# A change to a kernel

A Trainium2 kernel in raw Bass. Each change is traced through the code before it is run; then its result is given, and at the end why.

## The inputs

From the reference program:

~~~python
kernel_name = 'mk_adaln_d1_jaxref_r8_2e1f4e'
~~~

The reference program's inputs, by name, type and shape:

~~~text
L0_attn_x: float32 [4, 1024, 128]
L0_attn_wq_w: float32 [128, 128]
L0_attn_wq_b: float32 [128]
L0_attn_wk_w: float32 [128, 128]
L0_attn_wk_b: float32 [128]
L0_attn_wv_w: float32 [128, 128]
L0_attn_wv_b: float32 [128]
L0_attn_wo_w: float32 [128, 128]
L0_attn_wo_b: float32 [128]
L0_ffn_wg: float32 [8, 128]
L0_ffn_w1: float32 [8, 256, 128]
L0_ffn_w3: float32 [8, 256, 128]
L0_ffn_w2: float32 [8, 128, 256]
L0_c: float32 [4, 128]
L0_wmod: float32 [128, 768]
~~~

## The kernel

This version passes the check below. Parts that the changes do not touch are left out, as marked.

~~~python
from contextlib import ExitStack
import numpy as np
import concourse.bass as bass
from concourse import mybir
F32 = mybir.dt.float32
F32R = mybir.dt.float32r
BF16 = mybir.dt.bfloat16
ALU = mybir.AluOpType
ACT = mybir.ActivationFunctionType
X = mybir.AxisListType.X
ds = bass.ds
P = 128
B, L, D = 4, 1024, 128
NH, HD = 16, 8
E, I = 8, 256
CH = 512
NCH = B * L // CH
NB = L // P
CB = CH // P
G = 4
UNITS = B * NH // G
NF = E * I // P
HR = P // G
SR = 3 * HD
ROWS = SR + 2
BUFS = 3
MASKED = -3.0e38
EPS = 1e-5
START = 1
SA, CA, GA, SB, CB_, GB = range(6)
RING = 3
B_SCORES, B_CTX, B_MAX, B_MISC = 0, 3, 4, 7
def key_steps():
    out = []
    for c in range(2):
        for kb in range(CB * (c + 1)):
            out.append((c, kb, max(0, kb - CB * c) * P))
    return out
KEYS = key_steps()
NQ = len(KEYS)
SLOTS = NQ * G
LEAD = 2 * G
CTX_EVAC = [G * (q + 2) for q in (CB - 1, NQ - 1)]
ACT_LEAD = CTX_EVAC[1] - SLOTS + 1
DIAGONAL = [q for q, (c, kb, _) in enumerate(KEYS) if kb >= CB * c]
def max_pieces():
    def heads_by(w):
        n = CH // w
        return [range(h, min(h + n, G)) for h in range(0, G, n)]
    out = []
    for qb in range(CB):
        w = (qb + 1) * P
        out += [(hs, qb, 0, w, 0) for hs in heads_by(w)]
    first = len(out)
    for qb in range(CB, NB):
        w = (qb - CB + 1) * P
        out += [(hs, qb, CH, w, 1) for hs in heads_by(w)] + [(hs, qb, 0, CH, 0) for hs in heads_by(CH)]
    return out, first
PIECES, FIRST_CHUNK_PIECES = max_pieces()
NP = len(PIECES)
NEG0_AT = FIRST_CHUNK_PIECES + 4
NEG0_READ_AT = NEG0_AT + 2
LAST_PIECE_BY = SLOTS - 8
NEG1_AT = SLOTS - 6
CTX0_AT = CTX_EVAC[0] - LEAD + 5
def pieces_before():
    time = []
    for n in range(LAST_PIECE_BY):
        score = CH - KEYS[(n + LEAD) % SLOTS // G][2]
        values = 4 * (CH - KEYS[n // G][2]) if n % G == 0 else 0
        time.append(score + values)
    cost = [64 + w * len(heads) for heads, _, _, w, _ in PIECES]
    m, spent, passed, out = 0, 0, 0, []
    for n in range(LAST_PIECE_BY):
        passed += time[n] / sum(time)
        while m < NP and spent < passed * sum(cost):
            spent += cost[m]
            m += 1
        out.append(m)
    return out[:-1] + [NP] * (SLOTS - LAST_PIECE_BY + 1)
BEFORE = pieces_before()
def build(nc, x, w_in5, cols_in, bv, wo, wgT, w1T, w3T, w2T, cT, wmod,
          rope, ident, mask_up, before, out):
    q_dram = nc.dram_tensor("q_split", (UNITS * G, ROWS, L), F32R, kind="Internal").ap()
    k_dram = nc.dram_tensor("k_split", (UNITS * G, SR, L), F32R, kind="Internal").ap()
    ew_dram = nc.dram_tensor("expert_w", (E, B * L), F32, kind="Internal").ap()
    with ExitStack() as ctx:
        def sb(name, shape, dt=F32, where=ctx):
            return where.enter_context(nc.sbuf_tensor(name, shape, dt))
        def sem(name):
            return ctx.enter_context(nc.semaphore(name))
        ps = ctx.enter_context(nc.psum_tensor("ps", [P, 8, CH], F32))
        x_sb = sb("x_sb", [P, B * NB, D])
        wo_sb, identf = sb("wo_sb", [P, D]), sb("identf", [P, P])
        identb = sb("identb", [P, P], BF16)
# ... lines 96 to 104 left out
        gb_chunk, gb_now = sb("gb_chunk", [P, B, 2]), sb("gb_now", [P, 1])
        power = sb("power", [P, NB])
        stats, moments = sb("stats", [P, NB, 6]), sb("moments", [P, NB, 2])
        var_eps, rstd = sb("var_eps", [P, NB]), sb("rstd", [P, NB])
        logits = sb("logits", [P, B * NB, E])
        v_all = sb("v_all", [P, UNITS, NB, G * HD])
        ctx_all = sb("ctx_all", [P, UNITS, NB, G * HD])
        def region(*tenants):
            out, sizes = {}, []
            for t in tenants:
                stack = ExitStack()
                sizes.append((sum(int(np.prod(s[1:])) * (2 if d == BF16 else 4) for _, s, d in t), t))
                for name, shape, dt in t:
                    out[name] = sb(name, shape, dt, stack)
                stack.close()
            most = max(s for s, _ in sizes)
            sb(f"region_{len(regions)}", [P, most // 4])
            regions.append(most)
            return out
# ... lines 124 to 127 left out
        q_s = [r1[f"q{k}"] for k in range(BUFS)]
# ... lines 129 to 145 left out
        rope_sb, w_proj, bv_sb, wmod_sb, mask_f, xn, h_t, rot1, rot2, qk_f, qk_hi, qk_lo = (
            r3[n] for n in ("rope_sb", "w_proj", "bv_sb", "wmod_sb", "mask_f", "xn", "h_t", "rot1", "rot2", "qk_f", "qk_hi", "qk_lo"))
        k_s = [r1["k0"], r1["k1"], r3["k2"]]
# ... lines 149 to 160 left out
        ew_t = sb("ew_t", [P, 2, P])
        names = """waited mask_set w_loaded c_loaded x_loaded silu_c_done mod_mm mod_chain mod_done const_set
            ln_stats ln_moments ln_eps rstd_ready mod_cur xn_ready xt_done h_ready v_proj qk_proj rope_read
            qkf_ready hi_ready lo_ready v_evac scratch_written rows_zeroed rows_set zeros_written k2_set
# ... lines 165 to 169 left out
        S = {n: sem(n) for n in names}
# ... lines 171 to 177 left out
        UNIT_DMAS, NEG_DMAS = 8, 4
        N_WEIGHT_DMAS = 9
        SPLIT_DMAS = 2 * 2 * 3
        def wait_alone(eng, semaphore, value):
            eng.wait_ge(semaphore, value)
            eng.sem_inc(S["waited"], 1)
        def norm_stats(dve, n0, done):
            for j in range(NB):
                last = nc.vector.bn_stats(stats[:, j, :], x_sb[:, ds(n0 + j, 1), :].rearrange("p a d -> p (a d)"))
            last.then_inc(S["ln_stats"], 1)
            wait_alone(dve, S["ln_stats"], done)
            for j in range(NB):
                last = nc.vector.bn_aggr(moments[:, j, :], stats[:, j, :])
            last.then_inc(S["ln_moments"], 1)
        def norm_rows(dve, n0, half, dst):
            for a in range(CB):
                j = CB * half + a
                last = nc.vector.tensor_scalar(
                    dst[:, half, a, :], x_sb[:, ds(n0 + j, 1), :].rearrange("p a d -> p (a d)"),
                    moments[:, j, 0:1], rstd[:, j:j + 1], ALU.subtract, ALU.mult)
            last.then_inc(S["xn_ready"], 1)
        def rstd_of(pool, done):
            wait_alone(pool, S["ln_moments"], done)
            nc.gpsimd.tensor_scalar(var_eps[:], moments[:, :, 1], EPS, None, ALU.add).then_inc(S["ln_eps"], 1)
            pool.wait_ge(S["ln_eps"], done)
            nc.gpsimd.tensor_tensor(rstd[:], var_eps[:], power[:], ALU.pow).then_inc(S["rstd_ready"], 1)
        from_start = [S[n] for n in """h_ready xt_done qk_proj qkf_ready lo_ready scratch_written v_evac
            rope_read ctx2_tp att_mm h2lo_ready logit_mm logit_read att_evac att_tp x2_ready ctx_tp
            ctx_finished ctx_evac y_evac o_ready""".split()] + neg_loaded + [out_written]
        @block.sync
        def _(sp):
            for semaphore in from_start:
                sp.sem_inc(semaphore, START)
            with sp.Fori(0, B) as b:
                sp.dma_start(x_sb[:, ds(b * NB, NB), :],
                             x_v[:, ds(b, 1)].rearrange("p a n d -> p (a n) d")).then_inc(S["x_loaded"], 16)
                wait_alone(sp, S["x_loaded"], 16 * b + 16)
            with sp.Fori(0, B) as b:
                for k in range(2):
                    cs = slice(k * CH, (k + 1) * CH)
                    for s in range(2):
                        n = 4 * b + (2 * k + s + 1)
                        dst = (q_dram, k_dram)[s][ds(NH * b, NH)]
                        sp.wait_ge(S["hi_ready"], n)
                        for slot in ((0, 1), (0, 2))[s]:
                            sp.dma_start(dst[:, HD * slot:HD * (slot + 1), cs].bitcast(F32), qk_hi[:, s, k, :].bitcast(F32)
                                         ).then_inc(S["scratch_written"], 16)
                        sp.wait_ge(S["lo_ready"], n + START)
                        slot = (2, 1)[s]
                        sp.dma_start(dst[:, HD * slot:HD * (slot + 1), cs].bitcast(F32), qk_lo[:, s, k, :].bitcast(F32)
                                     ).then_inc(S["scratch_written"], 16)
            sp.wait_ge(S["scratch_written"], 16 * SPLIT_DMAS * B + START)
            sp.wait_ge(S["zeros_written"], 16)
            def load_unit(w, k):
                sp.wait_ge(S["units_done"], w + 1)
                for h in range(G):
                    q_src = q_dram[ds(G * w + h, 1)].rearrange("a r t -> (a r) t")
                    k_src = k_dram[ds(G * w + h, 1)].rearrange("a r t -> (a r) t")
                    sp.dma_start(q_s[k][HR * h:HR * h + ROWS, :].bitcast(F32), q_src.bitcast(F32)
                                 ).then_inc(qk_loaded[k], 16)
                    sp.dma_start(k_s[k][HR * h:HR * h + SR, h, :].bitcast(F32), k_src.bitcast(F32)
                                 ).then_inc(qk_loaded[k], 16)
            def load_neg(u, k, c):
                sp.wait_ge(S["neg_evac"], 2 * u + (c + 1))
                for h in range(G):
                    sp.dma_start(q_s[k][HR * h + SR:HR * h + ROWS, c * CH:(c + 1) * CH].bitcast(F32),
                                 neg_t[2 * h:2 * h + 2, c, :].bitcast(F32)).then_inc(neg_loaded[c], 16)
            sp.wait_ge(S["rows_set"], 1)
            load_unit(0, 0)
            load_unit(1, 1)
            for n, src in enumerate((w1T, w3T, w2T)):
                sp.dma_start(w_in[:, n, :], src).then_inc(S["w_in_loaded"], 16)
            for c in range(2):
                load_neg(0, 0, c)
            sp.wait_ge(S["k2_set"], 1)
            LOOPED = (UNITS - 2) // BUFS
            with sp.Fori(0, LOOPED) as t:
                for k in range(BUFS):
                    load_unit(BUFS * t + (k + 2), (k + 2) % BUFS)
                    for c in range(2):
                        load_neg(BUFS * t + (k + 1), (k + 1) % BUFS, c)
            for u in range(BUFS * LOOPED, UNITS - 1):
                if u + 2 < UNITS:
                    load_unit(u + 2, (u + 2) % BUFS)
                for c in range(2):
                    load_neg(u + 1, (u + 1) % BUFS, c)
            sp.wait_ge(S["ewt_ready"], 1)
            for half in range(2):
                for n in range(NB * 2):
                    t0 = (half * 2 * NB + n) * P
                    sp.dma_start(ew_dram[:, t0:t0 + P], ew_t[n * E:(n + 1) * E, half, :]).then_inc(S["ew_written"], 16)
            sp.wait_ge(S["ew_written"], 16 * B * NB)
            sp.wait_ge(S["wlo_ready"], B)
            def load_wb(i, e):
                sp.dma_start(wb[:, e, :], ew_dram[e, ds(i * CH, CH)].partition_broadcast(P)).then_inc(wb_loaded[e], 16)
            def store(i):
                sp.wait_ge(S["o_ready"], i + 1 + START)
                sp.dma_start(out_v[:, ds(CB * i, CB), :], o_sb[:]).then_inc(out_written, 16)
            for e in range(E):
                load_wb(0, e)
            with sp.Fori(0, NCH - 1) as i:
                for e in range(E):
                    sp.wait_ge(S["gw_done"], NF * i + (2 * e + 2))
                    load_wb(i + 1, e)
                store(i)
            store(NCH - 1)
            sp.wait_ge(out_written, 16 * NCH + START)
        @block.gpsimd
        def _(pool):
            nc.gpsimd.memset(power[:], -0.5).then_inc(S["const_set"], 1)
            nc.gpsimd.memset(v_unit[:], 0.0).then_inc(S["const_set"], 1)
            pool.wait_ge(S["const_set"], 2)
            nc.gpsimd.memset(v_unit[:, :, :, :, HD:HD + 1], 1.0).then_inc(S["const_set"], 1)
            with pool.Fori(0, B) as b:
                rstd_of(pool, b + 1)
                for k in range(2):
                    for s in range(2):
                        n = 4 * b + (2 * k + s + 1)
                        pool.wait_ge(S["rope_read"], n + START)
                        pool.wait_ge(S["lo_ready"], 4 * b + START)
                        nc.gpsimd.tensor_tensor(qk_f[:, s, k, :], rot1[:, s, :], rot2[:, s, :], ALU.add
                                                ).then_inc(S["qkf_ready"], 1)
            def stage_v(w, k):
                pool.wait_ge(S["units_done"], w + 1)
                nc.gpsimd.tensor_copy(
                    v_unit[:, k, :, :, 0:HD],
                    v_all[:, ds(w, 1)].rearrange("p a n (h d) -> p (a n) h d", h=G)).then_inc(S["v_staged"], 1)
            def mask_diagonals(u, c):
                for q in DIAGONAL[CB * c:CB * (c + 1)]:
                    off = KEYS[q][2]
                    wait_alone(pool, S["score_banks_free"], SLOTS * u + (G * (q + 1) + RING))
                    tile = probs[:, q % BUFS, :, off:off + P]
                    nc.gpsimd.affine_select(out=tile, in_=tile, compare_op=ALU.is_ge, fill=0.0, base=0,
                                            pattern=[[0, G], [1, P]], channel_multiplier=-1
                                            ).then_inc(S["mask_done"], 1)
            pool.wait_ge(S["v_evac"], NCH + START)
            pool.wait_ge(S["const_set"], 3)
            stage_v(0, 0)
            with pool.Fori(0, (UNITS - 1) // BUFS) as t:
                for k in range(BUFS):
                    mask_diagonals(BUFS * t + k, 0)
                    stage_v(BUFS * t + (k + 1), (k + 1) % BUFS)
                    mask_diagonals(BUFS * t + k, 1)
            for c in range(2):
                mask_diagonals(UNITS - 1, c)
            pool.wait_ge(S["ctx_finished"], 2 * UNITS + START)
            pool.wait_ge(S["w_in_loaded"], 48)
            with pool.Fori(0, B) as b:
                for k in range(2):
                    pool.wait_ge(S["ctx2_tp"], 2 * b + START)
                    for g in range(NH // G):
                        last = nc.gpsimd.tensor_copy(
                            ctx_st[:, k, :, g * G * HD:(g + 1) * G * HD],
                            ctx_all[:, ds(4 * b + g, 1), CB * k:CB * (k + 1), :].rearrange("p a n d -> p (a n) d"))
                    last.then_inc(S["ctx_staged"], 1)
                rstd_of(pool, B + b + 1)
                for k in range(2):
                    pool.wait_ge(S["h2hi_ready"], 2 * b + (k + 1))
                    nc.gpsimd.tensor_tensor(h2_lo[:, ds((2 * b + k) * CH, CH)], h2_t[:, k, :],
                                            h2_hi[:, ds((2 * b + k) * CH, CH)].bitcast(F32), ALU.subtract
                                            ).then_inc(S["h2lo_ready"], 1)
                pool.wait_ge(S["whi_ready"], b + 1)
                for n, (hi, lo) in enumerate(((w1_hi, w1_lo), (w3_hi, w3_lo), (w2_hi, w2_lo))):
                    last = nc.gpsimd.tensor_tensor(lo[:, ds(b * CH, CH)], w_in[:, n, ds(b * CH, CH)],
                                                   hi[:, ds(b * CH, CH)].bitcast(F32), ALU.subtract)
                last.then_inc(S["wlo_ready"], 1)
            with pool.Fori(0, NCH) as i:
                for f in range(NF):
                    if f % 2 == 0:
                        pool.wait_ge(wb_loaded[f // 2], 16 * i + 16)
                    pool.wait_ge(S["g_done"], NF * i + (f + 1))
                    nc.gpsimd.tensor_tensor(gw_f[:, f % 4, :], g_f[:, f % 4, :], wb[:, f // 2, :], ALU.mult
                                            ).then_inc(S["gw_done"], 1)
        @block.scalar
        def _(act):
# ... lines 353 to 358 left out
            act.dma_start(beforej[:], before).then_inc(S["w_loaded"], 16)
            act.wait_ge(S["rows_zeroed"], 1)
            act.dma_start(q_dram[:, SR:ROWS, :].bitcast(F32),
                          k_s[0][0:UNITS * G, 0:2, :].bitcast(F32)).then_inc(S["zeros_written"], 16)
            act.sem_inc(S["score_banks_free"], RING)
            act.wait_ge(S["c_loaded"], 32)
            nc.scalar.activation(silu_c[:], c_sb[:], ACT.Silu).then_inc(S["silu_c_done"], 1)
            act.wait_ge(S["mod_done"], 1)
            with act.Fori(0, B) as b:
# ... lines 368 to 373 left out
                for k in range(2):
                    for s in range(2):
                        act.wait_ge(S["qkf_ready"], 4 * b + (2 * k + s + 1) + START)
                        act.wait_ge(S["scratch_written"], 16 * SPLIT_DMAS * b + START)
                        nc.scalar.activation(qk_hi[:, s, k, :], qk_f[:, s, k, :], ACT.Copy
                                             ).then_inc(S["hi_ready"], 1)
            def exp(u, n):
                q, h = divmod(n, G)
                off = KEYS[q][2]
                act.wait_ge(S["scores_ready"], SLOTS * u + (n + 1))
                if h == 0:
                    act.wait_ge(S["probs_given_back"], NQ * u + (q + 1))
                nc.scalar.activation(probs[:, q % BUFS, h, off:], ps[:, B_SCORES + n % RING, off:],
                                     ACT.Exp, scale=float(HD) ** -0.5).then_inc(S["score_banks_free"], 1)
            def evacuate_context(u, c):
                act.wait_ge(S["probs_given_back"], NQ * u + (BUFS + (CB, NQ)[c]))
                act.wait_ge(S["ctx_tp"], 2 * u + START)
                nc.scalar.activation(cat[:, c, :], ps[:, B_CTX, :], ACT.Copy).then_inc(S["ctx_evac"], 1)
            def unit(u, last=False):
                for n in range(ACT_LEAD, SLOTS + ACT_LEAD):
                    if n < SLOTS:
                        exp(u, n)
                    elif not last:
                        exp(u + 1, n - SLOTS)
                    if n in CTX_EVAC:
                        evacuate_context(u, CTX_EVAC.index(n))
# ... lines 400 to 407 left out
            with act.Fori(0, B) as b:
# ... lines 409 to 416 left out
                for k in range(2):
                    act.wait_ge(S["xt_done"], NCH + 2 * b + (k + 1) + START)
                    act.wait_ge(S["h2lo_ready"], 2 * b + START)
                    act.wait_ge(S["logit_mm"], 2 * b + START)
                    nc.scalar.activation(h2_t[:, k, :], ps[:, 6 + k, :], ACT.Identity, bias=mod_now2[:, SB:SB + 1],
                                         scale=mod_now2[:, CB_:CB_ + 1]).then_inc(S["h_ready"], 1)
                for k in range(2):
                    act.wait_ge(S["h_ready"], NCH + 2 * b + (k + 1) + START)
                    nc.scalar.activation(h2_hi[:, ds((2 * b + k) * CH, CH)], h2_t[:, k, :], ACT.Copy
                                         ).then_inc(S["h2hi_ready"], 1)
            act.wait_ge(S["lmax_sub"], 1)
            nc.scalar.activation(ew[:], ew[:], ACT.Exp).then_inc(S["ex_ready"], 1)
            def silu(i, f):
                act.wait_ge(S["h_banks"], NF * i + (f + 1))
                nc.scalar.activation(s_f[:, f % 4, :], ps[:, 2 * (f % 2), :], ACT.Silu).then_inc(S["silu_done"], 1)
            def keep_hi(i, f):
                act.wait_ge(S["gw_done"], NF * i + (f + 1))
                nc.scalar.activation(g_hi[:, f % 4, :], gw_f[:, f % 4, :], ACT.Copy).then_inc(S["ghi_done"], 1)
            def chunk(i, last=False):
                for f in range(NF):
                    if f + 1 < NF:
                        keep_hi(i, f + 1)
                    elif not last:
                        keep_hi(i + 1, 0)
                    if f + 3 < NF:
                        silu(i, f + 3)
                    elif not last:
                        silu(i + 1, f + 3 - NF)
            for f in range(3):
                silu(0, f)
            keep_hi(0, 0)
            with act.Fori(0, NCH - 1) as i:
                chunk(i)
            chunk(NCH - 1, last=True)
        @block.vector
        def _(dve):
            def own_rows(k):
                for h in range(G):
                    last = nc.vector.memset(k_s[k][HR * h:HR * (h + 1), h, :].bitcast(F32), 1.0)
                return last
            last = nc.vector.memset(k_s[0][:].bitcast(F32), 0.0).then_inc(S["rows_zeroed"], 1)
            nc.vector.memset(k_s[1][:].bitcast(F32), 0.0)
            for k in range(BUFS):
                last = nc.vector.memset(q_s[k][:].bitcast(F32), 0.0)
            last.then_inc(S["rows_zeroed"], 1)
            dve.wait_ge(S["rows_zeroed"], 2)
            dve.wait_ge(S["zeros_written"], 16)
            own_rows(0)
            own_rows(1).then_inc(S["rows_set"], 1)
            dve.wait_ge(S["mod_mm"], 1)
            nc.vector.tensor_copy(mod[:].rearrange("p s b -> p (s b)"), ps[:, 7, 0:6 * B]).then_inc(S["mod_chain"], 1)
            dve.wait_ge(S["mod_chain"], 1)
            for slot in (CA, CB_):
                nc.vector.tensor_scalar(mod[:, slot, :], mod[:, slot, :], 1.0, None, ALU.add)
            n = 1
            for slot in (GA, GB):
                nc.vector.tensor_scalar(gate_sign[:], mod[:, slot, :], 0.0, 2.0, ALU.is_ge, ALU.mult)
                nc.vector.scalar_tensor_tensor(gate_abs[:], mod[:, slot, :], -1.0, mod[:, slot, :], ALU.mult, ALU.max
                                               ).then_inc(S["mod_chain"], 1)
                n += 1
                dve.wait_ge(S["mod_chain"], n)
                nc.vector.tensor_scalar(gate_abs[:], gate_abs[:], 0.25, None, ALU.max).then_inc(S["mod_chain"], 1)
                n += 1
                dve.wait_ge(S["mod_chain"], n)
                nc.vector.scalar_tensor_tensor(mod[:, slot, :], gate_sign[:], -1.0, gate_abs[:], ALU.add, ALU.mult
                                               ).then_inc(S["mod_chain"], 1)
                n += 1
                dve.wait_ge(S["mod_chain"], n)
            for k in range(2):
                last = nc.vector.tensor_copy(gb_chunk[:, :, k], mod[:, GB, :])
            last.then_inc(S["mod_done"], 1)
            dve.wait_ge(S["mod_done"], 1)
            dve.wait_ge(S["w_loaded"], 16 * N_WEIGHT_DMAS)
            nc.vector.tensor_copy(identb[:], identf[:])
            nc.vector.tensor_copy(maskb[:], mask_f[:]).then_inc(S["mask_set"], 1)
            with dve.Fori(0, B) as b:
                wait_alone(dve, S["x_loaded"], 16 * b + 16)
                norm_stats(dve, NB * b, b + 1)
                dve.wait_ge(S["h_ready"], 2 * b + START)
                nc.vector.tensor_copy(mod_now[:], mod[:, :, ds(b, 1)].rearrange("p s a -> p (s a)")
                                      ).then_inc(S["mod_cur"], 1)
                dve.wait_ge(S["rstd_ready"], b + 1)
                dve.wait_ge(S["xt_done"], 2 * b + START)
                for k in range(2):
                    norm_rows(dve, NB * b, k, xn)
                for k in range(2):
                    cs = slice(k * CH, (k + 1) * CH)
                    dve.wait_ge(S["v_proj"], 2 * b + (k + 1))
                    for a in range(CB):
                        last = nc.vector.tensor_tensor(
                            v_all[:, ds(4 * b, 4), CB * k + a, :],
                            ps[:, 6 + k, a * P:(a + 1) * P].rearrange("p (g d) -> p g d", g=4),
                            bv_sb[:].rearrange("p (g d) -> p g d", g=4), ALU.add)
                    last.then_inc(S["v_evac"], 1)
                    for s in range(2):
                        dve.wait_ge(S["qk_proj"], 4 * b + (2 * k + s + 1) + START)
                        dve.wait_ge(S["qkf_ready"], 4 * b + 2 * k + START)
                        nc.vector.scalar_tensor_tensor(rot1[:, s, :], ps[:, 2 + 2 * s, :], cols[:, 2 * s:2 * s + 1],
                                                       rope_sb[:, 0, cs], ALU.add, ALU.mult)
                        nc.vector.scalar_tensor_tensor(rot2[:, s, :], ps[:, 3 + 2 * s, :],
                                                       cols[:, 2 * s + 1:2 * s + 2], rope_sb[:, 1, cs], ALU.add,
                                                       ALU.mult).then_inc(S["rope_read"], 1)
                for k in range(2):
                    for s in range(2):
                        dve.wait_ge(S["hi_ready"], 4 * b + (2 * k + s + 1))
                        dve.wait_ge(S["scratch_written"], 16 * SPLIT_DMAS * b + START)
                        nc.vector.tensor_tensor(qk_lo[:, s, k, :], qk_f[:, s, k, :], qk_hi[:, s, k, :].bitcast(F32),
                                                ALU.subtract).then_inc(S["lo_ready"], 1)
            def reduce_piece(m, v, k):
                heads, qb, _, w, part = PIECES[m]
                n = len(heads)
                dve.wait_ge(S["pieces_ready"], NP * v + (m + 1))
                nc.vector.tensor_reduce(neg[:, part, heads[0]:heads[-1] + 1, qb % CB],
                                        ps[:, B_MAX + (NP * k + m) % RING, 0:n * w].rearrange("p (n w) -> p n w", n=n),
                                        axis=X, op=ALU.max, negate=True).then_inc(S["reduced"], 1)
            def split_neg(c, v):
                dst = neg_split[:, c].rearrange("p q h s -> p h q s")
                src = neg[:, 0]
                dve.wait_ge(S["reduced"], NP * v + (NP if c else FIRST_CHUNK_PIECES))
                if c:
                    nc.vector.tensor_tensor(negm[:], neg[:, 0], neg[:, 1], ALU.min).then_inc(S["neg_min"], 1)
                    dve.wait_ge(S["neg_min"], v + 1)
                    src = negm[:]
                nc.vector.tensor_copy(dst[:, :, :, 0], src).then_inc(S["neg_hi"], 1)
                dve.wait_ge(S["neg_hi"], 2 * v + (c + 1))
                nc.vector.tensor_tensor(dst[:, :, :, 1], src, dst[:, :, :, 0].bitcast(F32), ALU.subtract
                                        ).then_inc(S["neg_lo"], 1)
            def read_neg(c, v):
                dve.wait_ge(S["neg_tp"], 2 * v + (c + 1))
                dve.wait_ge(neg_loaded[c], 16 * NEG_DMAS * v + START)
                nc.vector.tensor_copy(neg_t[:, c, :], ps[0:8, B_MISC, :]).then_inc(S["neg_evac"], 1)
            def finish_context(c, u):
                heads = ps[:, B_MISC, :].rearrange("p (a h r) -> p a h r", a=CB, h=G)
                dve.wait_ge(S["ctx_tp"], 2 * u + (c + 1) + START)
                nc.vector.reciprocal(rsum[:], heads[:, :, :, HD]).then_inc(S["sums_done"], 1)
                dve.wait_ge(S["sums_done"], 2 * u + (c + 1))
                nc.vector.tensor_tensor(
                    ctx_all[:, ds(u, 1), CB * c:CB * (c + 1), :].rearrange("p a n (h d) -> p (a n) h d", h=G),
                    heads[:, :, :, 0:HD], rsum[:].unsqueeze(3).broadcast_to([P, CB, G, HD]), ALU.mult
                ).then_inc(S["ctx_finished"], 1)
            def maxima(v, k, m):
                if m == FIRST_CHUNK_PIECES:
                    split_neg(0, v)
                if m == FIRST_CHUNK_PIECES + 1:
                    dve.wait_ge(S["neg_lo"], 2 * v + 1)
                if m == NEG0_READ_AT:
                    read_neg(0, v)
                reduce_piece(m, v, k)
                if m == NP - 1:
                    split_neg(1, v)
            def unit(u, k, last=False):
                for n in range(SLOTS):
                    if not last:
                        for m in range(BEFORE[n - 1] if n else 0, BEFORE[n]):
                            maxima(u + 1, (k + 1) % BUFS, m)
                        if n == NEG1_AT + 1:
                            read_neg(1, u + 1)
                    if n == CTX0_AT + 1:
                        finish_context(0, u)
                finish_context(1, u)
            for m in range(NP):
                maxima(0, 0, m)
            read_neg(1, 0)
            dve.wait_ge(S["scratch_written"], 16 * SPLIT_DMAS * B + START)
            nc.vector.memset(k_s[2][:].bitcast(F32), 0.0).then_inc(S["rows_zeroed"], 1)
            dve.wait_ge(S["rows_zeroed"], 3)
            own_rows(2).then_inc(S["k2_set"], 1)
            with dve.Fori(0, (UNITS - 1) // BUFS) as t:
                for k in range(BUFS):
                    unit(BUFS * t + k, k)
            unit(UNITS - 1, 0, last=True)
            with dve.Fori(0, B) as b:
                dve.wait_ge(S["h_ready"], NCH + 2 * b + START)
                nc.vector.tensor_copy(mod_now2[:], mod[:, :, ds(b, 1)].rearrange("p s a -> p (s a)")
                                      ).then_inc(S["mod_cur"], 1)
                dve.wait_ge(S["mod_cur"], B + b + 1)
                for k in range(2):
                    dve.wait_ge(S["att_mm"], 2 * b + (k + 1) + START)
                    dve.wait_ge(S["att_tp"], 2 * b + START)
                    nc.vector.tensor_scalar(att_t[:, k, :], ps[:, 2 + k, :], cols[:, 4:5], mod_now2[:, GA:GA + 1],
                                            ALU.add, ALU.mult).then_inc(S["att_evac"], 1)
                for k in range(2):
                    rows = x_sb[:, ds(NB * b + CB * k, CB), :]
                    dve.wait_ge(S["att_tp"], 2 * b + (k + 1) + START)
                    nc.vector.tensor_tensor(rows, ps[:, 4 + k, :].rearrange("p (a d) -> p a d", a=CB), rows, ALU.add
                                            ).then_inc(S["x2_ready"], 1)
                wait_alone(dve, S["x2_ready"], 2 * b + 2 + START)
                norm_stats(dve, NB * b, B + b + 1)
                dve.wait_ge(S["rstd_ready"], B + b + 1)
                dve.wait_ge(S["xt_done"], NCH + 2 * b + START)
                for k in range(2):
                    norm_rows(dve, NB * b, k, xn2)
                for k in range(2):
                    dve.wait_ge(S["logit_mm"], 2 * b + (k + 1) + START)
                    nc.vector.tensor_copy(logits[:, ds(NB * b + CB * k, CB), :],
                                          ps[:, k, 0:CB * E].rearrange("p (a e) -> p a e", a=CB)
                                          ).then_inc(S["logit_read"], 1)
            step = [0]
            def chained(ins):
                step[0] += 1
                ins.then_inc(S["route_chain"], 1)
                dve.wait_ge(S["route_chain"], step[0])
            T = B * NB
            dve.wait_ge(S["logit_read"], NCH + START)
            by_e = logits[:].unsqueeze(3).broadcast_to([P, T, E, E])
            by_j = logits[:].unsqueeze(2).broadcast_to([P, T, E, E])
# ... lines 623 to 642 left out
            def gate(i, f):
                dve.wait_ge(S["silu_done"], NF * i + (f + 1))
                nc.vector.tensor_tensor(g_f[:, f % 4, :], ps[:, 2 * (f % 2) + 1, :], s_f[:, f % 4, :], ALU.mult
                                        ).then_inc(S["g_done"], 1)
            def keep_lo(i, f):
                dve.wait_ge(S["ghi_done"], NF * i + (f + 1))
                nc.vector.tensor_tensor(g_lo[:, f % 4, :], gw_f[:, f % 4, :], g_hi[:, f % 4, :].bitcast(F32),
                                        ALU.subtract).then_inc(S["glo_done"], 1)
            def chunk(i, last=False):
                nc.vector.tensor_copy(gb_now[:], gb_chunk[:].rearrange("p b k -> p (b k)")[:, ds(i, 1)]
                                      ).then_inc(S["gb_cur"], 1)
                for f in range(NF):
                    if f + 1 < NF:
                        keep_lo(i, f + 1)
                    elif not last:
                        keep_lo(i + 1, 0)
                    if f == NF - 1:
                        dve.wait_ge(S["gb_cur"], i + 1)
                        dve.wait_ge(S["y_mm"], i + 1)
                        nc.vector.tensor_scalar(y_sb[:], ps[:, 4, :], gb_now[:, 0:1], None, ALU.mult
                                                ).then_inc(S["y_evac"], 1)
                    if f + 3 < NF:
                        gate(i, f + 3)
                    elif not last:
                        gate(i + 1, f + 3 - NF)
                dve.wait_ge(S["y_tp"], i + 1)
                dve.wait_ge(out_written, 16 * i + START)
                nc.vector.tensor_tensor(o_sb[:], ps[:, 5, :].rearrange("p (a d) -> p a d", a=CB),
                                        x_sb[:, ds(CB * i, CB), :], ALU.add).then_inc(S["o_ready"], 1)
# ... lines 672 to 678 left out
        def _(pe):
# ... lines 680 to 690 left out
            with pe.Fori(0, B) as b:
                pe.wait_ge(S["h_ready"], 2 * b + START)
                for k in range(2):
                    pe.wait_ge(S["xn_ready"], 2 * b + (k + 1))
                    for a in range(CB):
                        last = tp(ps[:, k, a * P:(a + 1) * P], xn[:, k, a, :], identf[:])
                    last.then_inc(S["xt_done"], 1)
                pe.wait_ge(S["v_evac"], 2 * b + START)
                for k in range(2):
                    pe.wait_ge(S["h_ready"], 2 * b + (k + 1) + START)
# ... lines 701 to 703 left out
                    last.then_inc(S["v_proj"], 1)
                    pe.wait_ge(S["rope_read"], 4 * b + 2 * k + START)
                    for s in range(2):
                        mm(ps[:, 2 + 2 * s, :], w_proj[:, 2 * s, :], h_t[:, k, :], start=True, stop=True)
                        mm(ps[:, 3 + 2 * s, :], w_proj[:, 2 * s + 1, :], h_t[:, k, :], start=True, stop=True
                           ).then_inc(S["qk_proj"], 1)
            def max_piece(m, v, k, first=False):
                heads, qb, c0, w, part = PIECES[m]
                if not first or m >= RING:
                    pe.wait_ge(S["reduced"], NP * v + (m - RING + 1))
                bank = B_MAX + (NP * k + m) % RING
                for n, h in enumerate(heads):
                    last = mm(ps[:, bank, n * w:(n + 1) * w], q_s[k][:, qb * P:(qb + 1) * P],
                              k_s[k][:, h, c0:c0 + w], start=True, stop=True)
                    if part == 1 or qb < CB:
                        last = mm(ps[:, bank, (n + 1) * w - P:(n + 1) * w], identb[:], maskb[:],
                                  start=False, stop=True, skip_group_check=True)
                last.then_inc(S["pieces_ready"], 1)
            def turn_neg(c, v):
                pe.wait_ge(S["neg_lo"], 2 * v + (c + 1))
                for qb in range(CB):
                    last = tp(ps[0:8, B_MISC, qb * P:(qb + 1) * P],
                              neg_split[:, c, qb].rearrange("p h s -> p (h s)").bitcast(F32), identf[:])
                last.then_inc(S["neg_tp"], 1)
            def turn_context(c, u):
                pe.wait_ge(S["ctx_evac"], 2 * u + (c + 1) + START)
                for a in range(CB):
                    last = tp(ps[:, B_MISC, a * P:(a + 1) * P], cat[:, c, a * P:(a + 1) * P], identf[:])
                last.then_inc(S["ctx_tp"], 1)
            def weigh_values(q, u, k):
# ... lines 734 to 746 left out
                last.then_inc(S["probs_given_back"], 1)
            def score(u, k, n):
                q, h = divmod(n, G)
                c, kb, off = KEYS[q]
                if kb == h == 0:
                    pe.wait_ge(neg_loaded[c], 16 * NEG_DMAS * (u + 1) + START)
                pe.wait_ge(S["score_banks_free"], SLOTS * u + (n + 1))
                mm(ps[:, B_SCORES + n % RING, off:], k_s[k][:, h, kb * P:(kb + 1) * P],
                   q_s[k][:, c * CH + off:(c + 1) * CH], start=True, stop=True).then_inc(S["scores_ready"], 1)
            def unit(u, t, k, last=False):
                km = (k + 1) % BUFS
                if not last:
                    pe.wait_ge(qk_loaded[km], 16 * UNIT_DMAS * (t + (1 if km else 2)))
                for n in range(SLOTS):
                    if n + LEAD < SLOTS:
                        score(u, k, n + LEAD)
                    elif not last:
                        score(u + 1, km, n + LEAD - SLOTS)
                    if not last:
                        for m in range(BEFORE[n - 1] if n else 0, BEFORE[n]):
                            if m == NEG0_AT:
                                pe.wait_ge(S["ctx_finished"], 2 * u + START)
                                turn_neg(0, u + 1)
                            max_piece(m, u + 1, km)
                        if n == NEG1_AT:
                            pe.wait_ge(S["ctx_finished"], 2 * u + 1 + START)
                            turn_neg(1, u + 1)
                    if n % G == 0:
                        weigh_values(n // G, u, k)
                    if n in (CTX0_AT, SLOTS - 1):
                        c = int(n == SLOTS - 1)
                        if last:
                            pe.wait_ge(S["ctx_finished"], 2 * u + c + START)
                        else:
                            pe.wait_ge(S["neg_evac"], 2 * u + (3 + c))
                        turn_context(c, u)
            pe.wait_ge(qk_loaded[0], 16 * UNIT_DMAS)
            for m in range(NP):
                if m == NEG0_AT:
                    turn_neg(0, 0)
                max_piece(m, 0, 0, first=True)
            pe.wait_ge(S["neg_evac"], 1)
            turn_neg(1, 0)
            for n in range(LEAD):
                score(0, 0, n)
            with pe.Fori(0, (UNITS - 1) // BUFS) as t:
                for k in range(BUFS):
                    unit(BUFS * t + k, t, k)
            unit(UNITS - 1, (UNITS - 1) // BUFS, 0, last=True)
            pe.wait_ge(S["ctx_finished"], 2 * UNITS + START)
            with pe.Fori(0, B) as b:
                pe.wait_ge(S["logit_read"], 2 * b + START)
                for k in range(2):
# ... lines 800 to 803 left out
                for k in range(2):
                    pe.wait_ge(S["ctx2_evac"], 2 * b + (k + 1))
                    pe.wait_ge(S["att_evac"], 2 * b + START)
                    mm(ps[:, 2 + k, :], wo_sb[:], ctx_t[:, k, :], start=True, stop=True).then_inc(S["att_mm"], 1)
                for k in range(2):
                    pe.wait_ge(S["att_evac"], 2 * b + (k + 1) + START)
# ... lines 810 to 813 left out
                for k in range(2):
                    pe.wait_ge(S["xn_ready"], NCH + 2 * b + (k + 1))
                    pe.wait_ge(S["h_ready"], NCH + 2 * b + START)
                    for a in range(CB):
                        last = tp(ps[:, 6 + k, a * P:(a + 1) * P], xn2[:, k, a, :], identf[:])
                    last.then_inc(S["xt_done"], 1)
                for k in range(2):
                    pe.wait_ge(S["h_ready"], NCH + 2 * b + (k + 1) + START)
                    for a in range(CB):
                        last = mm(ps[:, k, a * E:(a + 1) * E], h2_t[:, k, a * P:(a + 1) * P], wg_sb[:],
# ... lines 824 to 829 left out
            last.then_inc(S["ewt_mm"], 1)
            def up(i, f, first=False):
                if not first or f >= 2:
                    pe.wait_ge(S["g_done"], NF * i + (f - 1))
                fs, tok = slice(f * P, (f + 1) * P), ds(i * CH, CH)
                for n, (hi, lo) in enumerate(((w1_hi, w1_lo), (w3_hi, w3_lo))):
                    bank = ps[:, 2 * (f % 2) + n, :]
                    mm(bank, hi[:, fs], h2_hi[:, tok], start=True, stop=False)
                    mm(bank, hi[:, fs], h2_lo[:, tok], start=False, stop=False)
                    last = mm(bank, lo[:, fs], h2_hi[:, tok], start=False, stop=True)
                last.then_inc(S["h_banks"], 1)
            def down(i, f):
                fs = slice(f * P, (f + 1) * P)
                if f == 0:
                    pe.wait_ge(S["y_evac"], i + START)
                pe.wait_ge(S["glo_done"], NF * i + (f + 1))
                mm(ps[:, 4, :], w2_hi[:, fs], g_hi[:, f % 4, :], start=f == 0, stop=False)
                mm(ps[:, 4, :], w2_hi[:, fs], g_lo[:, f % 4, :], start=False, stop=False)
                last = mm(ps[:, 4, :], w2_lo[:, fs], g_hi[:, f % 4, :], start=False, stop=f == NF - 1)
                if f == NF - 1:
                    last.then_inc(S["y_mm"], 1)
            def chunk(i, last_chunk=False):
                for f in range(NF):
                    down(i, f)
                    if f + 3 < NF:
                        up(i, f + 3)
                    elif not last_chunk:
                        up(i + 1, f + 3 - NF)
                pe.wait_ge(S["y_evac"], i + 1 + START)
                pe.wait_ge(S["o_ready"], i + START)
                for a in range(CB):
                    last = tp(ps[:, 5, a * P:(a + 1) * P], y_sb[:, a * P:(a + 1) * P], identf[:])
                last.then_inc(S["y_tp"], 1)
            pe.wait_ge(S["wlo_ready"], B)
            pe.wait_ge(S["h2lo_ready"], NCH + START)
            pe.wait_ge(S["ewt_ready"], 1)
            for f in range(3):
# ... lines 867 to 870 left out
def constants():
# ... lines 872 to 876 left out
    rope = np.stack([np.tile(np.concatenate([cos, cos]), (NH, 1)), np.tile(np.concatenate([-sin, sin]), (NH, 1))], 1)
# ... lines 878 to 880 left out
    before = np.tile((e[None, :] < e[:, None]).astype(f32)[None], (P, 1, 1))
    return {"rope": rope.astype(f32), "ident": np.eye(P, dtype=f32), "mask_up": mask.astype(f32),
            "before": before}
def kernel(**inputs):
# ... lines 885 to 905 left out
    for name, arr in arrays.items():
        arr = np.ascontiguousarray(arr)
        feeds[f"in_{name}"] = arr
        args.append(nc.dram_tensor(f"in_{name}", arr.shape, mybir.dt.from_np(arr.dtype), kind="ExternalInput").ap())
    args.append(nc.dram_tensor("out_0", (B, L, D), F32, kind="ExternalOutput").ap())
# ... lines 911 to 913 left out
~~~

## The check

Each version is built for the chip and then run in the instruction-level simulator with its race detector on. The run must end, and the outputs must be finite and agree with the reference within bounds. A version can fail by a data race, a semaphore race, a deadlock, NaN or inf, wrong values, a read of memory that it has not written, or a refusal by the build. The simulator fills memory that was never written with NaN and refuses most reads of bytes that still belong to an earlier tile.

## Change 1, to the kernel above

~~~diff
--- before.py
+++ after.py
@@ -68,7 +68,7 @@
     for n in range(LAST_PIECE_BY):
         score = CH - KEYS[(n + LEAD) % SLOTS // G][2]
         values = 4 * (CH - KEYS[n // G][2]) if n % G == 0 else 0
-        time.append(score + values)
+        time.append(score + values + 500)
     cost = [64 + w * len(heads) for heads, _, _, w, _ in PIECES]
     m, spent, passed, out = 0, 0, 0, []
     for n in range(LAST_PIECE_BY):
@@ -212,7 +212,7 @@
                 sp.dma_start(x_sb[:, ds(b * NB, NB), :],
                              x_v[:, ds(b, 1)].rearrange("p a n d -> p (a n) d")).then_inc(S["x_loaded"], 16)
                 wait_alone(sp, S["x_loaded"], 16 * b + 16)
-            with sp.Fori(0, B) as b:
+            def save_batch(b):
                 for k in range(2):
                     cs = slice(k * CH, (k + 1) * CH)
                     for s in range(2):
@@ -226,8 +226,6 @@
                         slot = (2, 1)[s]
                         sp.dma_start(dst[:, HD * slot:HD * (slot + 1), cs].bitcast(F32), qk_lo[:, s, k, :].bitcast(F32)
                                      ).then_inc(S["scratch_written"], 16)
-            sp.wait_ge(S["scratch_written"], 16 * SPLIT_DMAS * B + START)
-            sp.wait_ge(S["zeros_written"], 16)
             def load_unit(w, k):
                 sp.wait_ge(S["units_done"], w + 1)
                 for h in range(G):
@@ -242,9 +240,15 @@
                 for h in range(G):
                     sp.dma_start(q_s[k][HR * h + SR:HR * h + ROWS, c * CH:(c + 1) * CH].bitcast(F32),
                                  neg_t[2 * h:2 * h + 2, c, :].bitcast(F32)).then_inc(neg_loaded[c], 16)
+            save_batch(0)
+            sp.wait_ge(S["scratch_written"], 16 * SPLIT_DMAS + START)
+            sp.wait_ge(S["zeros_written"], 16)
             sp.wait_ge(S["rows_set"], 1)
-            load_unit(0, 0)
-            load_unit(1, 1)
+            for u in range(2):
+                load_unit(u, u)
+            with sp.Fori(1, B) as b:
+                save_batch(b)
+            sp.wait_ge(S["scratch_written"], 16 * SPLIT_DMAS * B + START)
             for n, src in enumerate((w1T, w3T, w2T)):
                 sp.dma_start(w_in[:, n, :], src).then_inc(S["w_in_loaded"], 16)
             for c in range(2):
@@ -288,8 +292,20 @@
             nc.gpsimd.memset(v_unit[:], 0.0).then_inc(S["const_set"], 1)
             pool.wait_ge(S["const_set"], 2)
             nc.gpsimd.memset(v_unit[:, :, :, :, HD:HD + 1], 1.0).then_inc(S["const_set"], 1)
-            with pool.Fori(0, B) as b:
-                rstd_of(pool, b + 1)
+            rstd_of(pool, 1)
+            nc.gpsimd.memset(k_s[1][:].bitcast(F32), 0.0)
+            for k in range(BUFS):
+                last = nc.gpsimd.memset(q_s[k][:].bitcast(F32), 0.0)
+            last.then_inc(S["rows_zeroed"], 1)
+            pool.wait_ge(S["rows_zeroed"], 2)
+            pool.wait_ge(S["zeros_written"], 16)
+            for k in range(2):
+                for h in range(G):
+                    last = nc.gpsimd.memset(k_s[k][HR * h:HR * (h + 1), h, :].bitcast(F32), 1.0)
+            last.then_inc(S["rows_set"], 1)
+            def rotate(b, last_batch=False):
+                if not last_batch:
+                    rstd_of(pool, b + 2)
                 for k in range(2):
                     for s in range(2):
                         n = 4 * b + (2 * k + s + 1)
@@ -297,6 +313,9 @@
                         pool.wait_ge(S["lo_ready"], 4 * b + START)
                         nc.gpsimd.tensor_tensor(qk_f[:, s, k, :], rot1[:, s, :], rot2[:, s, :], ALU.add
                                                 ).then_inc(S["qkf_ready"], 1)
+            with pool.Fori(0, B - 1) as b:
+                rotate(b)
+            rotate(B - 1, last_batch=True)
             def stage_v(w, k):
                 pool.wait_ge(S["units_done"], w + 1)
                 nc.gpsimd.tensor_copy(
@@ -450,19 +469,9 @@
             chunk(NCH - 1, last=True)
         @block.vector
         def _(dve):
-            def own_rows(k):
-                for h in range(G):
-                    last = nc.vector.memset(k_s[k][HR * h:HR * (h + 1), h, :].bitcast(F32), 1.0)
-                return last
-            last = nc.vector.memset(k_s[0][:].bitcast(F32), 0.0).then_inc(S["rows_zeroed"], 1)
-            nc.vector.memset(k_s[1][:].bitcast(F32), 0.0)
-            for k in range(BUFS):
-                last = nc.vector.memset(q_s[k][:].bitcast(F32), 0.0)
-            last.then_inc(S["rows_zeroed"], 1)
-            dve.wait_ge(S["rows_zeroed"], 2)
-            dve.wait_ge(S["zeros_written"], 16)
-            own_rows(0)
-            own_rows(1).then_inc(S["rows_set"], 1)
+            nc.vector.memset(k_s[0][:].bitcast(F32), 0.0).then_inc(S["rows_zeroed"], 1)
+            dve.wait_ge(S["x_loaded"], 16)
+            norm_stats(dve, 0, 1)
             dve.wait_ge(S["mod_mm"], 1)
             nc.vector.tensor_copy(mod[:].rearrange("p s b -> p (s b)"), ps[:, 7, 0:6 * B]).then_inc(S["mod_chain"], 1)
             dve.wait_ge(S["mod_chain"], 1)
@@ -489,9 +498,14 @@
             dve.wait_ge(S["w_loaded"], 16 * N_WEIGHT_DMAS)
             nc.vector.tensor_copy(identb[:], identf[:])
             nc.vector.tensor_copy(maskb[:], mask_f[:]).then_inc(S["mask_set"], 1)
-            with dve.Fori(0, B) as b:
-                wait_alone(dve, S["x_loaded"], 16 * b + 16)
-                norm_stats(dve, NB * b, b + 1)
+            def keep_lo_of(b):
+                for k in range(2):
+                    for s in range(2):
+                        dve.wait_ge(S["hi_ready"], 4 * b + (2 * k + s + 1))
+                        dve.wait_ge(S["scratch_written"], 16 * SPLIT_DMAS * b + START)
+                        nc.vector.tensor_tensor(qk_lo[:, s, k, :], qk_f[:, s, k, :], qk_hi[:, s, k, :].bitcast(F32),
+                                                ALU.subtract).then_inc(S["lo_ready"], 1)
+            def batch(b, first=False, last_batch=False):
                 dve.wait_ge(S["h_ready"], 2 * b + START)
                 nc.vector.tensor_copy(mod_now[:], mod[:, :, ds(b, 1)].rearrange("p s a -> p (s a)")
                                       ).then_inc(S["mod_cur"], 1)
@@ -499,6 +513,12 @@
                 dve.wait_ge(S["xt_done"], 2 * b + START)
                 for k in range(2):
                     norm_rows(dve, NB * b, k, xn)
+                if not first:
+                    keep_lo_of(b - 1)
+                if not last_batch:
+                    dve.wait_ge(S["xn_ready"], 2 * b + 2)
+                    wait_alone(dve, S["x_loaded"], 16 * (b + 1) + 16)
+                    norm_stats(dve, NB * (b + 1), b + 2)
                 for k in range(2):
                     cs = slice(k * CH, (k + 1) * CH)
                     dve.wait_ge(S["v_proj"], 2 * b + (k + 1))
@@ -510,18 +530,17 @@
                     last.then_inc(S["v_evac"], 1)
                     for s in range(2):
                         dve.wait_ge(S["qk_proj"], 4 * b + (2 * k + s + 1) + START)
-                        dve.wait_ge(S["qkf_ready"], 4 * b + 2 * k + START)
+                        dve.wait_ge(S["qkf_ready"], 4 * b + (k * (s + 1)) + START)
                         nc.vector.scalar_tensor_tensor(rot1[:, s, :], ps[:, 2 + 2 * s, :], cols[:, 2 * s:2 * s + 1],
                                                        rope_sb[:, 0, cs], ALU.add, ALU.mult)
                         nc.vector.scalar_tensor_tensor(rot2[:, s, :], ps[:, 3 + 2 * s, :],
                                                        cols[:, 2 * s + 1:2 * s + 2], rope_sb[:, 1, cs], ALU.add,
                                                        ALU.mult).then_inc(S["rope_read"], 1)
-                for k in range(2):
-                    for s in range(2):
-                        dve.wait_ge(S["hi_ready"], 4 * b + (2 * k + s + 1))
-                        dve.wait_ge(S["scratch_written"], 16 * SPLIT_DMAS * b + START)
-                        nc.vector.tensor_tensor(qk_lo[:, s, k, :], qk_f[:, s, k, :], qk_hi[:, s, k, :].bitcast(F32),
-                                                ALU.subtract).then_inc(S["lo_ready"], 1)
+            batch(0, first=True)
+            with dve.Fori(1, B - 1) as b:
+                batch(b)
+            batch(B - 1, last_batch=True)
+            keep_lo_of(B - 1)
             def reduce_piece(m, v, k):
                 heads, qb, _, w, part = PIECES[m]
                 n = len(heads)
@@ -580,7 +599,9 @@
             dve.wait_ge(S["scratch_written"], 16 * SPLIT_DMAS * B + START)
             nc.vector.memset(k_s[2][:].bitcast(F32), 0.0).then_inc(S["rows_zeroed"], 1)
             dve.wait_ge(S["rows_zeroed"], 3)
-            own_rows(2).then_inc(S["k2_set"], 1)
+            for h in range(G):
+                last = nc.vector.memset(k_s[2][HR * h:HR * (h + 1), h, :].bitcast(F32), 1.0)
+            last.then_inc(S["k2_set"], 1)
             with dve.Fori(0, (UNITS - 1) // BUFS) as t:
                 for k in range(BUFS):
                     unit(BUFS * t + k, k)
@@ -780,6 +801,8 @@
                         else:
                             pe.wait_ge(S["neg_evac"], 2 * u + (3 + c))
                         turn_context(c, u)
+            pe.wait_ge(S["v_evac"], NCH + START)
+            pe.wait_ge(S["rope_read"], 4 * B + START)
             pe.wait_ge(qk_loaded[0], 16 * UNIT_DMAS)
             for m in range(NP):
                 if m == NEG0_AT:
~~~

### Trace

1. Hunks, in order.
- `pieces_before`: adds 500 to each slot's time; alters `BEFORE`.
- SP: the save loop becomes `save_batch(b)`; batch 0 is saved, units 0 and 1 load after `scratch_written` >= 193, batches 1..3 follow, then the wait for 769.
- Pool: `rstd_of(pool, 1)` first; takes over the memsets of `k_s[1]`, `q_s[0..2]` and the own rows of `k_s[0]`, `k_s[1]` (`rows_zeroed`, `rows_set`); `rotate(b)` computes rstd of batch b+1 first.
- DVE: `norm_stats` runs one batch ahead; the lo split becomes `keep_lo_of(b - 1)` inside `batch(b)`; the `qkf_ready` wait becomes `4*b + k*(s+1) + START`; own rows of `k_s[2]` are inlined.
- PE: new waits `v_evac` >= 9 and `rope_read` >= 17 before `qk_loaded[0]`.

2. `BEFORE`. PE and DVE read the same list, it stays monotone and ends in NP from slot 39 (`LAST_PIECE_BY` = 40). First-chunk pieces number 1+2+4+4 = 11, the rest (1+4)+(2+4)+(4+4)+(4+4) = 27, so NP = 38, `NEG0_AT` = 15, `NEG0_READ_AT` = 17. `CTX0_AT` = 20 - 8 + 5 = 17. Could the shift create a cycle around `B_MISC`? PE at slot 17 waits `neg_evac` >= 2u+3, so piece 17 must be reached by DVE without PE passing slot 17; DVE needs `reduce_piece(16)`, so PE must issue piece 16 by slot 17.
Costs: first chunk 576 + 2*576 + 4*448 + 4*576 = 5824; qb 4: 5*576; qb 5: 6*576 = 3456; qb 6: 4*448 + 2304 = 4096; qb 7: 4608. Total 5824 + 2880 + 3456 + 4096 + 4608 = 20864. Pieces 0..15 cost 8704, a share of 0.417; piece 16 issues once `passed` exceeds that.
Widths per key step: 512, 384, 256, 128, 512, 512, 512, 512, 512, 384, 256, 128. Scores for n = 0..39 use q = 2..11: 4*(256+128+512*5+384+256+128) = 14848. Values q = 0..9: 4*(1280+2560+384) = 16896. Sum 31744, plus 20000 = 51744. Through n = 17: scores 1024+512+2048+2048+1024 = 6656; values 4*1792 = 7168; plus 9000 = 22824, share 0.441, above 0.417. 0.441*20864 = 9203 < 9280 (pieces 0..16), so `BEFORE[17]` = 17: piece 16 is issued, piece 17 is not. DVE reaches m = 17 in its own slot 18 or later: through n = 18, 23836/51744*20864 = 9611 > 9280, so slot 18. There `maxima` runs before `finish_context(0, u)` at `n == CTX0_AT + 1`; `read_neg(0)` comes first in `maxima`, ahead of `reduce_piece(17)`. No cycle forms.
`score(u+1, ...)` needing `neg_loaded[0]` starts at slot 40, long after.

3. Start-up. DVE zeroes `k_s[0]` (`rows_zeroed` 1); ACT waits >= 1 and copies zeros from `k_s[0]`. Could Pool's increment meet that wait? Pool first runs `rstd_of(pool, 1)`, which waits `ln_moments` >= 1, incremented by DVE after its memset in queue order, so the DVE increment is first. Pool's `tensor_tensor` pow reads `power` after `const_set` >= 2. Pool waits `rows_zeroed` >= 2 and `zeros_written` >= 16 before the 1.0 rows, and the loads wait on `rows_set`. The third increment is DVE's, after `scratch_written` >= 769, behind `rows_set` through SP. The memsets touch SBUF only, legal for GpSimd, starting at partitions 0, 32, 64, 96.

4. `x_loaded`. DVE waits >= 16, then 16(b+1)+16: 32, 48, 64. SP issues each load only after `wait_alone` on the one before, so each value is unambiguous.

5. `stats`, `moments`, `rstd`. `norm_stats(b+1)` overwrites `moments` after `xn_ready` >= 2b+2, so `norm_rows(b)` has finished. Pool's read of `moments` precedes `rstd_ready` b+1, which DVE waited on. Pool overwrites `rstd` after `ln_moments` >= b+2, behind that same `xn_ready` wait. Counts: four of each before the second phase, which waits B+b+1. `stats` is rewritten after `rstd_ready`, which follows `ln_moments`.

6. Does the delayed lo split deadlock? `lo_ready` starts at 1. Pool `rotate(0)`: rstd 2 needs `norm_stats` of batch 1, issued in `batch(0)` before the rope work, with no dependence on Pool beyond rstd 1. Adds wait `lo_ready` >= 1: met. `batch(1)`: `rstd_ready` 2 present; `xt_done` >= 3 present; `keep_lo_of(0)` waits `hi_ready` 1..4, from ACT after `qkf_ready` 2..5, from Pool after `rope_read` of batch 0. `lo_ready` reaches 5, which `rotate(1)` needs. ACT lines 368 to 373 are left out; they come before the hi copies of the same batch, and the hi copies of batch 0 precede ACT's batch 1. SP `save_batch(0)` waits `lo_ready` 2..5, then `scratch_written` reaches 1 + 192 = 193. ACT's hi copies of batch 1 and `keep_lo_of(1)` wait 193: no further save is issued until SP passes that value. Batch 2 waits 385: SP's batch-2 saves need `hi_ready` 9, which follows that wait. Last trip: `rotate(3)` needs 13, given by `keep_lo_of(2)` in `batch(3)`; `keep_lo_of(3)` follows. The chain runs through.

7. `qk_f` reuse. Pool writes batch b after `lo_ready` >= 4b+1, meaning all lo subtractions of b-1 are done, and these waited on `hi_ready`. `qk_lo` and `qk_hi` are rewritten only behind `scratch_written`.

8. `rot1`, `rot2`. Slot s is read by Pool add number 4b+2k+s+1. For k = 1, s = 0 the wait is 4b+1+1: add (k0, s0) done, the reader of slot 0. For k = 1, s = 1 it is 4b+2+1: add (k0, s1) done. For k = 0 it is 4b+1: all adds of b-1 done. The weaker wait is exact. PSUM banks 2..5 remain guarded by `qk_proj` and `rope_read` unchanged.

9. Early loads. Units 0 and 1 read heads 0..7, inside `ds(NH * 0, NH)`, written by batch 0 plus the zero rows. Later saves write heads 16 upward. `q_s[0]`, `q_s[1]`, `k_s[0]`, `k_s[1]` belong to `r1`, not to `r3`; the region contents are left out. `w_in` loads still follow 769, and `load_unit(2)` still follows 769 and `k2_set`.

10. PE may now see `qk_loaded[0]` early. `max_piece` writes banks 4..6 and `turn_neg` bank 7. DVE reads banks 2..5 until `rope_read` 17 and banks 6, 7 until `v_evac` 9; both new waits cover them. Banks 0, 1 are read by ACT until `h_ready`, which PE waited on for b = 3. `maskb` and `identb` are written by DVE before its batch work, and `v_evac` follows in queue order; lines 680 to 690 are left out. Score exps write `probs` only after `neg_loaded`, behind 769 on SP. DVE's `neg` writes follow `keep_lo_of(3)`; whether `neg` shares a region with `qk_lo` is left out.

11. Weighing. No printed line gives a cycle or an unordered access. The riskiest new access is PE's early write into banks 4..7, closed by the two added waits; next is the `rot` overwrite, closed by the exact `qkf_ready` count. The version is expected to pass.

Verdict before the run: it passes the check (chance of passing: 77 in 100).

### Result

The version failed with a data race.

~~~text
RaceCondition: Serialization hazard (Pool instruction with Q7 core 0 writing SBUF partitions 32-47 then Pool instruction with Q7 core 2 writing SBUF partitions 32-47): the earlier instruction is Pool instruction #20 and engine Pool is only synchronized with Pool instructions through #14 when the current instruction issues; two Q7 cores both reading, or both writing, the same 16 SBUF partitions at the same time can corrupt data and hang the Pool engine (seen on trn2 hardware). Make the Pool engine wait for the earlier instruction's completion before it issues the current one.
Earlier instruction:
I-662 :  PL Memset out=[dt.float32@k1_set+132096:[[4096, 32], [1, 1024]]] mode=Const constant=1065353216 
Current instruction:
I-674 :  PL TensorScalarPtr out=[dt.float32@var_eps_set:[[8, 128], [1, 8]]] in=[dt.float32@moments_set+1:[[16, 128], [2, 8]], 0.00001] op0=AluOpType.add reverse0=False op1=AluOpType.bypass reverse1=False apply_transpose=False is_tensor_scalar_addr=False is_scalar_tensor_tensor=False is_tensor_tensor_scan=False negate_second_output=False  update:S[ln_eps]++1
~~~

## Trying a fix

The message pairs two Pool writes over SBUF partitions 32-47. The earlier, instruction #20, is the 1.0 memset of `k_s[1][HR * h:HR * (h + 1), h, :]` with `h` = 1. It starts at partition 32, so Q7 core 0 serves partitions 32-47. The current one writes `var_eps` in `rstd_of(pool, b + 2)`; it starts at partition 0, so core 2 serves them. The `rows_zeroed` and `zeros_written` waits precede the 1.0 memsets and cover nothing after #14. `ln_moments` comes from DVE and covers none of the own-row memsets. The change set this off by moving the own-row memsets from DVE to Pool. Pool must wait for their completion before any full-height instruction. One wait on `rows_set` after the last memset covers the memsets of both `k_s[0]` and `k_s[1]` for every later Pool instruction. The other printed Pool compute operands start at partition 0.

~~~diff
--- before.py
+++ after.py
@@ -304,4 +304,5 @@
                     last = nc.gpsimd.memset(k_s[k][HR * h:HR * (h + 1), h, :].bitcast(F32), 1.0)
             last.then_inc(S["rows_set"], 1)
+            pool.wait_ge(S["rows_set"], 1)
             def rotate(b, last_batch=False):
                 if not last_batch:
~~~

`rows_set` rises once, on the last of the eight memsets, so the wait for 1 covers #20 and its siblings before `var_eps` is written. It depends only on Pool's own memsets, whose waits were already met, so no cycle forms. The full-height zeroing is already separated by `rows_zeroed` >= 2. The remaining risk is a hidden second fault: `neg` or `neg_split` may share a left-out region with `qk_lo` or `qk_hi` while late saves run. A pass is more likely than not. Chance of passing: 82 in 100.

The patched version passed the check.

The run confirms that `pool.wait_ge(S["rows_set"], 1)` orders the own-row memsets before the next `rstd_of`; the patched version was not run on a chip. The patch cures the fault and keeps the whole change. It gives up only the overlap of those memsets' tail with the next Pool instruction. The forecast's shared region for `neg` or `neg_split` was a guess at left-out lines; the pass shows no race there.

## Why change 1 failed

Two Q7 cores must not both write, or both read, the same 16 SBUF partitions at the same time, even in different tensors. The cores are counted from the start partition of the operand, so operands with different start partitions can put two cores on the same rows. That rule comes from the message, which reports corruption and hangs seen on trn2. The Trainium skill's GPSIMD Engine Reference agrees that consecutive Pool instructions are no barrier between cores. Before the change `own_rows` ran these memsets on DVE, so no Q7 core ran them.

The trace in hindsight. Step 3 stopped short at a sentence that is true but not enough: "The memsets touch SBUF only, legal for GpSimd, starting at partitions 0, 32, 64, 96." It checked the waits before the own-row memsets and SP's wait after them, but not their next neighbour on Pool. It never asked whether Pool program order, or a different destination tensor, makes the following `rstd_of(pool, b + 2)` safe. Step 5 visited that call only for `moments` and `rstd`.

The failing version had no Pool wait on `rows_set`, and the own-row memsets with `h` from 1 to 3 are the only printed Pool instructions with an operand that starts away from partition 0. With the skill's warning, that gap was ground for suspicion. Step 11's "No printed line gives a cycle or an unordered access" is therefore false, and it ranked the wrong accesses as riskiest. The counts of steps 2, 6, 8 and 10 hold, and the patched version needed no other repair to pass.

To carry over. When instructions are moved onto GpSimd, compare the start partitions of their operands with those of the Pool instructions before and after them. Where two operands that are both written, or both read, put different Q7 cores on the same 16 SBUF partitions, check that Pool waits for the earlier instruction's completion before it issues the later one, even when the tensors differ. Operands with the same start partition keep each core on its own rows and need no such wait for this hazard.
